# A change to a kernel

A Trainium2 kernel in raw Bass for eight cores. Each change is traced through the code before it is run; then its result is given, and at the end why.

## The inputs

The reference program's inputs, by name, type and shape, before any split over the cores:

~~~text
x: float32 [1, 2048, 256]
ctx_768: float32 [1, 1601, 192]
g_xattn: float32 [1]
g_ffn: float32 [1]
L0_xattn_Wq: float32 [256, 256]
L0_xattn_bq: float32 [256]
L0_xattn_Wk: float32 [192, 256]
L0_xattn_bk: float32 [256]
L0_xattn_Wv: float32 [192, 256]
L0_xattn_bv: float32 [256]
L0_xattn_Wo: float32 [256, 256]
L0_xattn_bo: float32 [256]
L0_ffn_router_W: float32 [2, 256, 6]
L0_ffn_router_b: float32 [2, 6]
L0_ffn_gate_bias: float32 [2, 6]
L0_ffn_exp_Wup: float32 [6, 256, 256]
L0_ffn_exp_bup: float32 [6, 256]
L0_ffn_exp_Wg: float32 [6, 256, 256]
L0_ffn_exp_bg: float32 [6, 256]
L0_ffn_exp_Wdown: float32 [6, 256, 256]
L0_ffn_exp_bdown: float32 [6, 256]
L0_ffn_share_Wup: float32 [256, 512]
L0_ffn_share_bup: float32 [512]
L0_ffn_share_Wg: float32 [256, 256]
L0_ffn_share_bg: float32 [256]
L0_ffn_share_Wdown: float32 [256, 256]
L0_ffn_share_bdown: float32 [256]
L0_ffn_norm_w: float32 [2, 256]
~~~

## The kernel

This version passes the check below. Parts that the changes do not touch are left out, as marked.

~~~python
from contextlib import ExitStack
import numpy as np
import concourse.bass as bass
from concourse import mybir
F32 = mybir.dt.float32
F32R = mybir.dt.float32r
ALU = mybir.AluOpType
ACT = mybir.ActivationFunctionType
AX = mybir.AxisListType
CORES = 8
P = 128
D = 256
C = D // P
NTOK = 2048
TOK = NTOK // CORES
TILES = TOK // P
DC = 192
DR = DC - P
KEYS = 1601
KPAD = KEYS + 1
KB = (KEYS + P - 1) // P
YN_HALF = (range(0, 7), range(7, KB))
SW = KEYS // 4
SB = [(0, SW), (SW, 2 * SW), (2 * SW, 3 * SW), (3 * SW, KPAD)]
TGRP = [range(0, 2), range(2, 6), range(6, 10), range(10, KB)]
NE = 6
ROUNDS = 2
UNITS = 2 + NE
SHARED = (1, 2)
DOWNS = UNITS - 1
DCOUNT = DOWNS - 1 + TILES
SCALE = 1.0 / float(np.sqrt(D // 8))
LN_EPS = 1e-5
RMS_EPS = 1e-6
A, B, E, A_LO = 0, 1, 2, 3
Y, YB, Y_LO, YE = 0, 1, 2, 3
PASSES = ((A, Y), (A_LO, Y), (A, Y_LO), (B, YB), (E, YE))
ONE_HI, ONE_LO = 64, 96
HI, LO = 0, 1
SUM_COL = DC
KW = 2 * P + DR
WQ = 0
WK = WQ + C * D
WV = WK + C * KW
WO = WV + C * D
WA = WO + C * D
WARM = 2 * P
ATT_PARTS = (slice(WQ, WK), slice(WK, WV), slice(WV, WO), slice(WO, WA))
MAT = C * D
WMATS = [3, 4] + [3] * (NE - 1)
WSETS = len(WMATS)
LATE_SETS = (5, 6)
BQ = 0
BU = BQ + C
BG = BU + C * UNITS
NCOL = BG + C * UNITS
R_RB = 0
R_GB = R_RB + NE * ROUNDS
R_G = R_GB + NE * ROUNDS
NROW = R_G + 2
W_HI, W_LO, W_HI2 = 0, 32, 64
TWO_HI, TWO_LO = 31, 96
LN_BANKS, Q_BANKS, Z_BANKS, VO_BANK = (0, 3), (1, 2), (0, 3, 1), 3
POOL_BLOCKS = 2
SCORE = ((4, 5, 6, 7), (0, 1, 2, 3))
U_BANK, UT_BANK, OUT_BANK = (4, 7), 5, (6, 4)
H_BANKS, G_BANKS, D_BANKS, R_BANK = (0, 1, 2), (3, 4), (5, 6), 7
XS_BANKS = (D_BANKS[0], G_BANKS[1])
WARM_START, WARM_GAP, WARM_NORM = 20, 3, 16
def weight_set(k):
    return k if k < SHARED[1] else k - 1
def up_mat(k):
    return 1 if k == SHARED[1] else 0
def gate_mat(k):
    return 2 if k in SHARED else 1
def down_mat(k):
    return 3 if k in SHARED else 2
def down_index(r, k):
    return DOWNS * r + (0 if k == 0 else k - 1)
def expert(k):
    return 0 if k == 0 else k - len(SHARED)
def late_unit(k):
    return 0 if k == 3 else k - 2
def wait(eng, sem, value):
    if value > 0:
        eng.wait_ge(sem, value)
def build(nc, x, ctxT, ctx, w_att, b_o, w_ffn, cols, rows, w_router, b_down, norm_rows, out):
    with ExitStack() as stack:
        place = [(nc.sbuf_base + 31) // 32 * 32]
        def at(name, shape, dt, offset):
            return nc.alloc_sbuf_tensor_at(name, shape, dt, offset=offset)
        def sb(name, shape, dt=F32):
            size = 4 * int(np.prod(shape[1:]))
            t = at(name, shape, dt, place[0])
            place[0] += (size + 31) // 32 * 32
            return t
        def sem(name):
            return stack.enter_context(nc.semaphore(name))
# ... lines 99 to 102 left out
        half = sb("half", [P, 1])
        tri = sb("tri", [P, NE, NE])
        tanh_g = sb("tanh_g", [P, 2])
        warm = sb("warm", [P, 1])
# ... lines 107 to 113 left out
        rsum = sb("rsum", [P, TILES])
        rsum2 = sb("rsum2", [P, TILES])
        rinv = sb("rinv", [P, TILES])
        scale_out = sb("scale_out", [P, TILES])
# ... lines 118 to 120 left out
        bn6 = sb("bn6", [P, 2, TILES, 6])
        mv = sb("mv", [P, 2, TILES, 2])
        var = sb("var", [P, 2, TILES])
        rstd = sb("rstd", [P, 2, TILES])
        sums = sb("sums", [P, TILES])
        root = sb("root", [P, TILES])
        rt_g = sb("rt_g", [P, TILES, NE])
        rt_b = sb("rt_b", [P, TILES, NE])
        rt_gt = sb("rt_gt", [P, TILES, NE, NE])
        rt_eq = sb("rt_eq", [P, TILES, NE, NE])
        rt_c = sb("rt_c", [P, TILES, NE])
        rt_s = sb("rt_s", [P, TILES])
        rt_w = sb("rt_w", [P, TILES, NE])
        rt_n = sb("rt_n", [P, TILES, NE])
        rt_wf = sb("rt_wf", [P, TILES, NE])
        x_in = sb("x_in", [P, TILES, D])
        u_low = at("u_low", [P, TILES, D], F32, place[0])
        x2 = sb("x2", [P, TILES, D])
        state = sb("state", [P, TILES, D])
# ... lines 140 to 157 left out
        w_hi, w_lo, w_raw = {}, {}, {}
        def place_set(s):
            w_hi[s] = sb(f"w_hi{s}", [P, WMATS[s] * MAT], F32R)
            w_raw[s] = at(f"w_raw{s}", [P, WMATS[s] * MAT], F32, place[0])
            w_lo[s] = sb(f"w_lo{s}", [P, WMATS[s] * MAT], F32R)
# ... lines 163 to 167 left out
        end = place[0]
# ... lines 169 to 177 left out
        end = place[0]
# ... lines 179 to 186 left out
        acc = sb("acc", [P, TILES, D + 1])
        sq = sb("sq", [P, TILES, D + 1])
        wT = sb("wT", [P, TOK], F32R)
        assert place[0] <= end, (place[0], end)
        assert end <= nc.sbuf_usable_end, (end, nc.sbuf_usable_end)
        ps = stack.enter_context(nc.psum_tensor("ps", [P, 8, 512], F32))
        ld_cols, ld_rows, ld_norm, ld_bo, ld_small = (sem(n) for n in (
            "ld_cols", "ld_rows", "ld_norm", "ld_bo", "ld_small"))
        ld_x = sem("ld_x")
        ld_wa = [sem(f"ld_wa{n}") for n in range(len(ATT_PARTS))]
        ld_y = [sem(f"ld_y{b}") for b in range(len(SB))]
        ld_yn = [sem(f"ld_yn{h}") for h in range(2)]
        ld_w = [sem(f"ld_w{s}") for s in range(WSETS)]
        out_done = sem("out_done")
        zeroed, ident_done, warm_done, pads_done, tri_done, half_done, one_rows, twos, small_hi, small_lo = (sem(n) for n in (
            "zeroed", "ident_done", "warm_done", "pads_done", "tri_done", "half_done", "one_rows", "twos", "small_hi", "small_lo"))
# ... lines 203 to 207 left out
        w_split_hi = [sem(f"w_split_hi{s}") for s in range(WSETS)]
        w_split_lo = [sem(f"w_split_lo{s}") for s in range(WSETS)]
        tanh_done = sem("tanh_done")
        ln_st, ln_ag, ln_var, ln_rs, ln_done, lnT_mm, lnT_hi, lnT_lo = (sem(n) for n in (
            "ln_st", "ln_ag", "ln_var", "ln_rs", "ln_done", "lnT_mm", "lnT_hi", "lnT_lo"))
        q_mm, q_act, q_dve, z_mm, z_act, z_dve = (sem(n) for n in ("q_mm", "q_act", "q_dve", "z_mm", "z_act", "z_dve"))
        wvo_mm, wvo_sum, wvo_act, wvo_dve = (sem(n) for n in ("wvo_mm", "wvo_sum", "wvo_act", "wvo_dve"))
        s_mm, s_max, s_max4, s_neg, s_exp = (sem(n) for n in ("s_mm", "s_max", "s_max4", "s_neg", "s_exp"))
        t_mm, t_act, t_dve = (sem(n) for n in ("t_mm", "t_act", "t_dve"))
        sum_done, inv_done, gate_done, u_part, u_mm, u_dve, uT_mm, uT_act, uT_dve, o_mm, o_x2 = (sem(n) for n in (
            "sum_done", "inv_done", "gate_done", "u_part", "u_mm", "u_dve", "uT_mm", "uT_act", "uT_dve", "o_mm", "o_x2"))
        xT_mm, xs_act, xs_dve = (sem(n) for n in ("xT_mm", "xs_act", "xs_dve"))
        h_mm, h_act, h_dve, g_mm, g_act, a_mul, a_sum, a_act, a_dve, a_pool, d_mm = (sem(n) for n in (
            "h_mm", "h_act", "h_dve", "g_mm", "g_act", "a_mul", "a_sum", "a_act", "a_dve", "a_pool", "d_mm"))
        y_dve = [sem(f"y_dve{t}") for t in range(TILES)]
        r_mm, r_chain, r_tanh, r_sig, r_ready, wT_mm, wT_act = (sem(n) for n in (
            "r_mm", "r_chain", "r_tanh", "r_sig", "r_ready", "wT_mm", "wT_act"))
        eps_done, sq_act, ms_pool, y_norm, e_w, f_dve = (sem(n) for n in (
            "eps_done", "sq_act", "ms_pool", "y_norm", "e_w", "f_dve"))
        def f(ap):
            return ap.bitcast(F32)
        def mat(m):
            return slice(m * MAT, m * MAT + MAT)
        def raw_block(b):
            lo, hi = SB[b]
            return y_raw[:, 2 * lo:2 * hi].rearrange("p (h n) -> p h n", h=2)
        def yn_half(v, h):
            return v[:, YN_HALF[h][0]:YN_HALF[h][-1] + 1, :]
        def turned(t):
            return ps[:, XS_BANKS[t], 0:D].rearrange("p (c n) -> p c n", c=C)
        def down_place(r, k, t):
            if k == UNITS - 1:
                return (H_BANKS[(UNITS * r + k - 1) % 3], G_BANKS[0])[t], 0
            return D_BANKS[down_index(r, k) % 2], t * D
        block = stack.enter_context(nc.Block())
# ... lines 243 to 275 left out
        def _(pool):
# ... lines 277 to 289 left out
            def ln_root(n, t):
                pool.wait_ge(ln_var, TILES * n + t + 1)
                nc.gpsimd.tensor_tensor(rstd[:, n, t:t + 1], var[:, n, t:t + 1], half[:], ALU.pow).then_inc(ln_rs, 1)
# ... lines 293 to 321 left out
            nc.gpsimd.tensor_tensor(by_half[:, 1], raw, f(wr[:]).rearrange("p u c h e -> p h (u c) e")[:, 0],
                                    ALU.subtract).then_inc(small_lo, 1)
            pool.wait_ge(small_lo, 1)
            nc.gpsimd.tensor_copy(bd[0:W_HI2, :], f(bd_hi[0:W_HI2, :])).then_inc(small_lo, 1)
            pool.wait_ge(small_lo, 2)
            nc.gpsimd.tensor_tensor(bd[W_HI2:P, :], bd_raw[W_HI2:P, :], f(bd_hi[W_HI2:P, :]), ALU.subtract).then_inc(small_lo, 1)
            pool.wait_ge(small_lo, 3)
            def set_low(s, m):
                pool.wait_ge(w_split_hi[s], m + 1)
                nc.gpsimd.tensor_tensor(w_lo[s][:, mat(m)], w_raw[s][:, mat(m)], f(w_hi[s][:, mat(m)]),
                                        ALU.subtract).then_inc(w_split_lo[s], 1)
            for m in range(WMATS[0]):
                set_low(0, m)
            set_low(2, 0)
            for t in range(TILES):
                ln_root(1, t)
            pool.wait_ge(u_mm, TILES)
            nc.gpsimd.memset(acc[:, :, D:D + 1], float(np.sqrt(D * RMS_EPS))).then_inc(eps_done, 1)
            set_low(2, 1)
            set_low(2, 2)
            for s in range(3, WSETS):
                for m in range(WMATS[s]):
                    set_low(s, m)
            def norm_root(r, t):
                pool.wait_ge(sq_act, TILES * r + t + 1)
                nc.gpsimd.tensor_tensor(root[:, t:t + 1], sums[:, t:t + 1], half[:], ALU.pow).then_inc(ms_pool, 1)
            for r in range(ROUNDS):
                m = down_index(r, UNITS - 1)
                pool.wait_ge(a_act, C * m + 1)
                nc.gpsimd.tensor_tensor(a_lo[:, m % 3, 0], aa[:, m % 2, 0], f(a_hi[:, m % 3, 0]), ALU.subtract).then_inc(a_pool, 1)
                for t in range(TILES):
                    if r:
# ... lines 354 to 356 left out
        def _(act):
            def weights_high(n):
                act.wait_ge(ld_wa[n], 16)
                nc.scalar.copy(wa_hi[:, ATT_PARTS[n]], wa_raw[:, ATT_PARTS[n]]).then_inc(wa_split_hi[n], 1)
            def context_high(b):
                lo, hi = SB[b]
                act.wait_ge(ld_y[b], 16)
                nc.scalar.copy(yk[:, Y:YB + 1, lo:hi], raw_block(b)).then_inc(y_hi[b], 1)
            def rows_high(h):
                act.wait_ge(ld_yn[h], 16)
                nc.scalar.copy(yn_half(yn[:, :, HI, :], h), yn_half(yn_raw[:, :, LO, :], h)).then_inc(yn_split_hi, 1)
            def set_high(s, m):
                act.wait_ge(ld_w[s], 16)
                nc.scalar.copy(w_hi[s][:, mat(m)], w_raw[s][:, mat(m)]).then_inc(w_split_hi[s], 1)
# ... lines 371 to 393 left out
            def exponent(t):
                act.wait_ge(s_neg, t + 1)
                first = SCORE[t][0]
                nc.scalar.activation(prob[t][:, 0:3 * SW].rearrange("p (b n) -> p b n", b=3), ps[:, first:first + 3, 0:SW],
                                     ACT.Exp, bias=negm[:, t:t + 1], scale=SCALE,
                                     accum_out=rsum[:, t:t + 1]).then_inc(s_exp, 1)
                nc.scalar.activation(prob[t][:, 3 * SW:KEYS], ps[:, first + 3, 0:KEYS - 3 * SW], ACT.Exp,
                                     bias=negm[:, t:t + 1], scale=SCALE,
                                     accum_out=rsum2[:, t:t + 1]).then_inc(s_exp, 1)
            def probs_high(t, i):
                n, k0 = len(TGRP[i]) * P, TGRP[i][0] * P
                act.wait_ge(t_mm, 4 * t + i + 1)
                nc.scalar.copy(pT_hi[t][:, k0:k0 + n], ps[:, SCORE[t][i], 0:n]).then_inc(t_act, 1)
            def values_high(t):
                act.wait_ge(uT_mm, t + 1)
                nc.scalar.copy(uT_hi[:, t], ps[:, UT_BANK, t * D:t * D + D].rearrange("p (c n) -> p c n", c=C)).then_inc(uT_act, 1)
            order = [(1, 0), (0, 0), (1, 1), (0, 1), (1, 2), (0, 2), (1, 3)]
            order += [(s, m) for s in range(2, WSETS) for m in range(WMATS[s])]
            exponent(0)
            act.wait_ge(wvo_sum, 1)
            nc.scalar.copy(wvo_hi[:], vo[:].rearrange("p (c n) -> p c n", c=C)).then_inc(wvo_act, 1)
            for i in range(4):
                probs_high(0, i)
            exponent(1)
            act.wait_ge(half_done, 1)
            nc.scalar.activation(warm[:], half[:], ACT.Silu)
            probs_high(1, 0)
            probs_high(1, 1)
            values_high(0)
            probs_high(1, 2)
            probs_high(1, 3)
            for s, m in order[0:7]:
                set_high(s, m)
            values_high(1)
            for s, m in order[7:13]:
                set_high(s, m)
            def input_high(r, t):
                act.wait_ge(xT_mm, TILES * r + t + 1)
                nc.scalar.copy(xT_hi[:, :, t * P:t * P + P], turned(t)).then_inc(xs_act, 1)
            def after_up(r, k):
                n = UNITS * r + k
                wait(act, g_mm, n - 1)
                act.wait_ge(h_mm, n + 1)
                for c in range(C):
                    nc.scalar.activation(h_hi[:, n % 2, c, :], ps[:, H_BANKS[n % 3], c * TOK:c * TOK + TOK], ACT.Identity,
                                         bias=colp[:, BU + C * k + c:BU + C * k + c + 1]).then_inc(h_act, 1)
            def after_gate(r, k):
                n = UNITS * r + k
                wait(act, a_mul, C * (n - 1))
                act.wait_ge(g_mm, n + 1)
                for c in range(C):
                    nc.scalar.activation(sg[:, n % 2, c, :], ps[:, G_BANKS[n % 2], c * TOK:c * TOK + TOK], ACT.Silu,
                                         bias=colp[:, BG + C * k + c:BG + C * k + c + 1]).then_inc(g_act, 1)
            def activated_high(r, k):
                n, m = UNITS * r + k, down_index(r, k)
                if m >= 3:
                    round_, unit = divmod(m - 3, DOWNS)
                    act.wait_ge(d_mm, DCOUNT * round_ + unit + 1 + (TILES - 1 if unit == DOWNS - 1 else 0))
                if k == UNITS - 1:
                    for c in range(C):
                        act.wait_ge(a_mul, C * n + c + 1)
                        nc.scalar.copy(a_hi[:, m % 3, c], aa[:, m % 2, c]).then_inc(a_act, 1)
                else:
                    if k == SHARED[1]:
                        act.wait_ge(a_sum, r + 1)
                    else:
                        act.wait_ge(a_mul, C * n + C)
                    nc.scalar.copy(a_hi[:, m % 3], aa[:, m % 2]).then_inc(a_act, C)
            def squares(r, t):
                act.wait_ge(eps_done, 1)
                act.wait_ge(y_dve[t], DOWNS * (r + 1))
                nc.scalar.activation(sq[:, t, :], acc[:, t, :], ACT.Square, scale=1.0 / float(np.sqrt(D)), accum_out=sums[:, t:t + 1]).then_inc(sq_act, 1)
            LATER = [18, 18, 19, 21, 21, 22, 22, 22, 22]
            for r in range(ROUNDS):
                for t in range(TILES):
                    input_high(r, t)
                if r == 0:
                    for s, m in order[13:16]:
                        set_high(s, m)
                after_up(r, 0)
                if r == 0:
                    for s, m in order[16:18]:
                        set_high(s, m)
                for k in range(UNITS):
                    if k == 4:
                        act.wait_ge(wT_mm, r + 1)
                        nc.scalar.copy(wT[:], ps[:, R_BANK, 0:TOK]).then_inc(wT_act, 1)
                    if k < UNITS - 1:
                        after_up(r, k + 1)
# ... lines 483 to 485 left out
                    if k == 1:
                        act.wait_ge(r_sig, r + 1)
                        nc.scalar.activation(rt_w[:], rt_w[:], ACT.Tanh, scale=0.5).then_inc(r_tanh, 1)
                    if k == 3:
                        activated_high(r, SHARED[1])
                    if k >= 3:
                        activated_high(r, k)
                    if r == 0:
                        for s, m in order[LATER[k]:LATER[k + 1]]:
                            set_high(s, m)
                for t in range(TILES):
                    squares(r, t)
        @block.vector
        def _(dve):
            nc.vector.memset(f(warm_rows[:]), 1.0).then_inc(warm_done, 1)
            for t in range(TILES):
                if t == 0:
                    dve.wait_ge(ld_x, 16)
                nc.vector.bn_stats(bn6[:, 0, t, :], x_in[:, t, :]).then_inc(ln_st, 1)
                dve.wait_ge(ln_st, t + 1)
                nc.vector.bn_aggr(mv[:, 0, t, :], bn6[:, 0, t, :]).then_inc(ln_ag, 1)
                dve.wait_ge(ln_ag, t + 1)
                nc.vector.tensor_scalar(var[:, 0, t:t + 1], mv[:, 0, t, 1:2], LN_EPS, None, ALU.add).then_inc(ln_var, 1)
            def weights_low(n):
                dve.wait_ge(wa_split_hi[n], 1)
                nc.vector.tensor_tensor(wa_lo[:, ATT_PARTS[n]], wa_raw[:, ATT_PARTS[n]], f(wa_hi[:, ATT_PARTS[n]]),
                                        ALU.subtract).then_inc(wa_split_lo[n], 1)
            def context_low(b):
                lo, hi = SB[b]
                dve.wait_ge(y_hi[b], 1)
                nc.vector.tensor_tensor(yk[:, Y_LO, lo:hi], raw_block(b)[:, 0], f(yk[:, Y, lo:hi]), ALU.subtract).then_inc(y_lo, 1)
            def set_low(s, m):
                dve.wait_ge(w_split_hi[s], m + 1)
                nc.vector.tensor_tensor(w_lo[s][:, mat(m)], w_raw[s][:, mat(m)], f(w_hi[s][:, mat(m)]),
                                        ALU.subtract).then_inc(w_split_lo[s], 1)
            for t in range(TILES):
                dve.wait_ge(ln_rs, t + 1)
                nc.vector.tensor_scalar(ln_xn[:, t, :], x_in[:, t, :], mv[:, 0, t, 0:1], rstd[:, 0, t:t + 1],
                                        ALU.subtract, ALU.mult).then_inc(ln_done, 1)
            weights_low(0)
            for c in range(C):
                dve.wait_ge(lnT_hi, c + 1)
                nc.vector.tensor_tensor(xT_lo[:, c, :], ps[:, LN_BANKS[c], 0:TOK], f(xT_hi[:, c, :]),
                                        ALU.subtract).then_inc(lnT_lo, 1)
            weights_low(1)
            dve.wait_ge(ld_cols, 16)
# ... lines 532 to 545 left out
            def bank_max(t, b):
                lo, hi = SB[b]
                dve.wait_ge(s_mm, 4 * t + b + 1)
                nc.vector.tensor_reduce(bmax[:, t, b:b + 1], ps[:, SCORE[t][b], 0:min(hi, KEYS) - lo], AX.X,
                                        ALU.max).then_inc(s_max, 1)
            def neg_max(t):
                dve.wait_ge(s_max, 4 * t + 4)
                nc.vector.tensor_reduce(rmax[:, t:t + 1], bmax[:, t, :], AX.X, ALU.max).then_inc(s_max4, 1)
                dve.wait_ge(s_max4, t + 1)
                nc.vector.tensor_scalar(negm[:, t:t + 1], rmax[:, t:t + 1], -SCALE, None, ALU.mult).then_inc(s_neg, 1)
            def probs_low(t, i):
                n, k0 = len(TGRP[i]) * P, TGRP[i][0] * P
                dve.wait_ge(t_act, 4 * t + i + 1)
                nc.vector.tensor_tensor(pT_lo[t][:, k0:k0 + n], ps[:, SCORE[t][i], 0:n], f(pT_hi[t][:, k0:k0 + n]),
                                        ALU.subtract).then_inc(t_dve, 1)
            def inverse(t):
                one = slice(t, t + 1)
                total = u32[:, t, SUM_COL:SUM_COL + 1]
                dve.wait_ge(s_exp, 2 * t + 2)
                if t == 0:
                    dve.wait_ge(zeroed, 6)
                    dve.wait_ge(tanh_done, 1)
                nc.vector.tensor_tensor(total, rsum[:, one], rsum2[:, one], ALU.add).then_inc(sum_done, 1)
                dve.wait_ge(sum_done, t + 1)
                nc.vector.reciprocal(rinv[:, one], total).then_inc(inv_done, 1)
                dve.wait_ge(inv_done, t + 1)
                nc.vector.tensor_tensor(scale_out[:, one], rinv[:, one], tanh_g[:, 0:1], ALU.mult).then_inc(gate_done, 1)
            def values(t):
                dve.wait_ge(u_mm, t + 1)
                nc.vector.tensor_copy(u_low[:, t, 0:DC], ps[:, U_BANK[t], DC:2 * DC]).then_inc(u_part, 1)
                dve.wait_ge(u_part, t + 1)
                nc.vector.tensor_tensor(u32[:, t, 0:DC], ps[:, U_BANK[t], 0:DC], u_low[:, t, 0:DC], ALU.add).then_inc(u_dve, 1)
            def values_low(t):
                dve.wait_ge(uT_act, t + 1)
                nc.vector.tensor_tensor(uT_lo[:, t], ps[:, UT_BANK, t * D:t * D + D].rearrange("p (c n) -> p c n", c=C),
                                        f(uT_hi[:, t]), ALU.subtract).then_inc(uT_dve, 1)
            def residual(t):
                dve.wait_ge(o_mm, t + 1)
                dve.wait_ge(gate_done, t + 1)
                nc.vector.scalar_tensor_tensor(out=x2[:, t, :], in0=ps[:, OUT_BANK[t], 0:D], scalar=scale_out[:, t:t + 1],
                                               in1=x_in[:, t, :], op0=ALU.mult, op1=ALU.add).then_inc(o_x2, 1)
                dve.wait_ge(o_x2, t + 1)
                nc.vector.bn_stats(bn6[:, 1, t, :], x2[:, t, :]).then_inc(ln_st, 1)
            def variance(t):
                dve.wait_ge(ln_st, TILES + t + 1)
                nc.vector.bn_aggr(mv[:, 1, t, :], bn6[:, 1, t, :]).then_inc(ln_ag, 1)
                dve.wait_ge(ln_ag, TILES + t + 1)
                nc.vector.tensor_scalar(var[:, 1, t:t + 1], mv[:, 1, t, 1:2], LN_EPS, None, ALU.add).then_inc(ln_var, 1)
            def normed(t):
                dve.wait_ge(ln_rs, TILES + t + 1)
                nc.vector.tensor_scalar(state[:, t, :], x2[:, t, :], mv[:, 1, t, 0:1], rstd[:, 1, t:t + 1],
                                        ALU.subtract, ALU.mult).then_inc(ln_done, 1)
            def rows_low():
                dve.wait_ge(yn_split_hi, 1)
                nc.vector.tensor_tensor(yn_half(yn[:, :, LO, :], 0), yn_half(yn_raw[:, :, LO, :], 0), f(yn_half(yn[:, :, HI, :], 0)),
                                        ALU.subtract).then_inc(yn_split_lo[0], 1)
            context_low(2)
            bank_max(0, 0)
# ... lines 604 to 624 left out
            nc.vector.tensor_tensor(wvo_lo[:], vo[:].rearrange("p (c n) -> p c n", c=C), f(wvo_hi[:]),
                                    ALU.subtract).then_inc(wvo_dve, 1)
            values(0)
            probs_low(1, 0)
            probs_low(1, 1)
            values_low(0)
            probs_low(1, 2)
            probs_low(1, 3)
            inverse(1)
            set_low(1, 0)
            values(1)
            residual(0)
            values_low(1)
            variance(0)
            residual(1)
            variance(1)
            normed(0)
            normed(1)
            def input_low(r, t):
                dve.wait_ge(xs_act, TILES * r + t + 1)
                nc.vector.tensor_tensor(xT_lo[:, :, t * P:t * P + P], turned(t), f(xT_hi[:, :, t * P:t * P + P]),
                                        ALU.subtract).then_inc(xs_dve, 1)
            def h_low(r, k):
                n = UNITS * r + k
                dve.wait_ge(h_act, C * n + C)
                for c in range(C):
                    nc.vector.scalar_tensor_tensor(out=h_lo[:, n % 2, c, :], in0=ps[:, H_BANKS[n % 3], c * TOK:c * TOK + TOK],
                                                   scalar=colp[:, BU + C * k + c:BU + C * k + c + 1],
                                                   in1=f(h_hi[:, n % 2, c, :]), op0=ALU.add, op1=ALU.subtract).then_inc(h_dve, 1)
            def activated(r, k):
                n, m = UNITS * r + k, down_index(r, k)
                if k != SHARED[0]:
                    wait(dve, a_dve, C * (m - 1))
                for c in range(C):
                    dve.wait_ge(g_act, C * n + c + 1)
                    dst = as0[:, c, :] if k == SHARED[0] else aa[:, m % 2, c, :]
                    nc.vector.scalar_tensor_tensor(out=dst, in0=ps[:, H_BANKS[n % 3], c * TOK:c * TOK + TOK],
                                                   scalar=colp[:, BU + C * k + c:BU + C * k + c + 1],
                                                   in1=sg[:, n % 2, c, :], op0=ALU.add, op1=ALU.mult).then_inc(a_mul, 1)
            def shared_sum(r):
                dve.wait_ge(a_mul, C * (UNITS * r + SHARED[1]) + C)
                m = down_index(r, SHARED[1])
                nc.vector.tensor_tensor(aa[:, m % 2], aa[:, m % 2], as0[:], ALU.add).then_inc(a_sum, 1)
            def activated_low(r, k):
                m = down_index(r, k)
                chunks = slice(1, C) if k == UNITS - 1 else slice(0, C)
                dve.wait_ge(a_act, C * m + C)
                nc.vector.tensor_tensor(a_lo[:, m % 3, chunks], aa[:, m % 2, chunks], f(a_hi[:, m % 3, chunks]),
                                        ALU.subtract).then_inc(a_dve, C)
            CHAIN = 12
            def link(instruction, r, step):
                instruction.then_inc(r_chain, 1)
                dve.wait_ge(r_chain, CHAIN * r + step)
            def selected(r):
                def per_tile(first):
                    return rowp[:, first + r * NE:first + r * NE + NE].unsqueeze(1).broadcast_to([P, TILES, NE])
                if r == 0:
                    dve.wait_ge(ld_rows, 16)
                    dve.wait_ge(tri_done, 1)
                dve.wait_ge(r_mm, TILES * (r + 1))
                gates = ps[:, R_BANK, 0:TILES * P].rearrange("p (t n) -> p t n", t=TILES)
                link(nc.vector.tensor_tensor(rt_g[:], gates[:, :, 0:NE], per_tile(R_RB), ALU.add), r, 1)
                link(nc.vector.tensor_tensor(rt_g[:], gates[:, :, NE:2 * NE], rt_g[:], ALU.add), r, 2)
                link(nc.vector.tensor_tensor(rt_b[:], rt_g[:], per_tile(R_GB), ALU.add), r, 3)
                mine = rt_b[:].unsqueeze(3).broadcast_to([P, TILES, NE, NE])
                other = rt_b[:].unsqueeze(2).broadcast_to([P, TILES, NE, NE])
                nc.vector.tensor_tensor(rt_gt[:], other, mine, ALU.is_gt).then_inc(r_chain, 1)
                link(nc.vector.tensor_tensor(rt_eq[:], other, mine, ALU.is_equal), r, 5)
                link(nc.vector.tensor_tensor(rt_eq[:], rt_eq[:], tri[:].unsqueeze(1).broadcast_to([P, TILES, NE, NE]), ALU.mult), r, 6)
            def gate_difference(r):
                link(nc.vector.tensor_tensor(rt_gt[:], rt_gt[:], rt_eq[:], ALU.add), r, 7)
                link(nc.vector.tensor_reduce(rt_n[:], rt_gt[:], AX.X, ALU.add), r, 8)
                link(nc.vector.scalar_tensor_tensor(out=rt_w[:], in0=rt_n[:], scalar=2.0, in1=rt_g[:],
                                                    op0=ALU.is_lt, op1=ALU.mult), r, 9)
                link(nc.vector.tensor_reduce(rt_s[:], rt_w[:], AX.X, ALU.add), r, 10)
                nc.vector.scalar_tensor_tensor(out=rt_w[:], in0=rt_g[:], scalar=2.0,
                                               in1=rt_s[:].unsqueeze(2).broadcast_to([P, TILES, NE]),
                                               op0=ALU.mult, op1=ALU.subtract).then_inc(r_sig, 1)
                nc.vector.tensor_scalar(rt_c[:], rt_n[:], 2.0, 0.5, ALU.is_lt, ALU.mult).then_inc(r_chain, 1)
            def route(r):
                dve.wait_ge(r_tanh, r + 1)
                dve.wait_ge(r_chain, CHAIN * r + CHAIN - 1)
                for t in range(TILES):
                    wait(dve, y_dve[t], DOWNS * r)
                nc.vector.scalar_tensor_tensor(out=rt_wf[:], in0=rt_w[:], scalar=1.0, in1=rt_c[:],
                                               op0=ALU.add, op1=ALU.mult).then_inc(r_chain, 1)
                dve.wait_ge(r_chain, CHAIN * r + CHAIN)
                if r == 0:
                    dve.wait_ge(twos, 2)
# ... lines 714 to 717 left out
            def accumulate(r, k, tiles=range(TILES)):
# ... lines 719 to 722 left out
                for t in tiles:
# ... lines 724 to 732 left out
                    if k == SHARED[1]:
                        nc.vector.tensor_tensor(acc[:, t, 0:D], part, acc[:, t, 0:D], ALU.add).then_inc(y_dve[t], 1)
                    else:
                        nc.vector.scalar_tensor_tensor(out=acc[:, t, 0:D], in0=part, scalar=rt_wf[:, t, expert(k):expert(k) + 1],
                                                       in1=before[:, t, 0:D], op0=ALU.mult, op1=ALU.add).then_inc(y_dve[t], 1)
            for r in range(ROUNDS):
                for t in range(TILES):
                    input_low(r, t)
                if r == 0:
                    for m in range(1, WMATS[1]):
                        set_low(1, m)
                h_low(r, 0)
                selected(r)
                for k in range(UNITS):
                    if k < UNITS - 1 and k != 3:
                        h_low(r, k + 1)
                    if k == SHARED[1]:
# ... lines 750 to 786 left out
        def _(pe):
            def passes(dst, pairs, start=False, stop=False):
                for i, (left, right) in enumerate(pairs):
                    last = nc.tensor.matmul(dst, left, right, start=(start and i == 0), stop=(stop and i == len(pairs) - 1))
                return last
            def with_moving_high(terms):
                return [pair for wh, wl, vh, vl in terms for pair in ((wh, vh), (wl, vh))]
            def with_moving_low(terms):
                return [(wh, vl) for wh, wl, vh, vl in terms]
            def with_stationary_high(terms):
                return [pair for wh, wl, vh, vl in terms for pair in ((wh, vh), (wh, vl))]
            def with_stationary_low(terms):
                return [(wl, vh) for wh, wl, vh, vl in terms]
            def halves(start, n):
                return wa_hi[:, start:start + n], wa_lo[:, start:start + n]
            def keep_warm(n, bank):
                for _ in range(n):
                    nc.tensor.matmul(ps[:, bank, 0:WARM], warm_rows[:, 0:P], warm_rows[:], start=True, stop=True)
# ... lines 805 to 822 left out
            def value_weights():
                pe.wait_ge(wa_split_lo[2], 1)
                pe.wait_ge(wa_split_lo[3], 1)
                for j in range(C):
                    terms = [halves(WV + c * D + j * P, P) + halves(WO + c * D, D) for c in range(C)]
                    m = passes(ps[:, VO_BANK, j * D:j * D + D], with_moving_high(terms) + with_moving_low(terms), start=True, stop=True)
                m.then_inc(wvo_mm, 1)
            def key_weights(part, c):
                start = WK + c * KW + {A: 0, B: P, E: P + DR}[part]
                return halves(start, P)
# ... lines 833 to 873 left out
            def prob_transposes(t):
                pe.wait_ge(pads_done, TILES)
                pe.wait_ge(s_exp, 2 * t + 2)
                for i, group in enumerate(TGRP):
                    for n, kb in enumerate(group):
                        m = nc.tensor.transpose(ps[:, SCORE[t][i], n * P:n * P + P], prob[t][:, kb * P:kb * P + P], ident[:])
                    m.then_inc(t_mm, 1)
            def value_product(t, i):
# ... lines 882 to 895 left out
                if i == len(TGRP) - 1:
                    m.then_inc(u_mm, 1)
            def value_transposes(t):
                pe.wait_ge(u_dve, t + 1)
                if t == 0:
                    pe.wait_ge(t_dve, 2)
                for c in range(C):
                    m = nc.tensor.transpose(ps[:, UT_BANK, t * D + c * P:t * D + c * P + P], u32[:, t, c * P:c * P + P], ident[:])
                m.then_inc(uT_mm, 1)
            def attention_out(t):
                pe.wait_ge(uT_act, t + 1)
                if t == 0:
                    pe.wait_ge(wvo_dve, 1)
                    pe.wait_ge(t_dve, 3)
                terms = [(uT_hi[:, t, c, :], uT_lo[:, t, c, :], wvo_hi[:, c, :], wvo_lo[:, c, :]) for c in range(C)]
                passes(ps[:, OUT_BANK[t], 0:D], with_stationary_high(terms), start=True)
                pe.wait_ge(uT_dve, t + 1)
                passes(ps[:, OUT_BANK[t], 0:D], with_stationary_low(terms), stop=True).then_inc(o_mm, 1)
            def input_transposes(r, t):
                if r == 0:
                    pe.wait_ge(ln_done, TILES + t + 1)
                    pe.wait_ge(t_dve, 4 * t + 4)
                else:
                    pe.wait_ge(y_norm, TILES * (r - 1) + t + 1)
                for c in range(C):
                    m = nc.tensor.transpose(ps[:, XS_BANKS[t], c * P:c * P + P], state[:, t, c * P:c * P + P], ident[:])
                m.then_inc(xT_mm, 1)
# ... lines 923 to 937 left out
            def w(s, m, c, e):
                start = (m * C + c) * D + e * P
                return w_hi[s][:, start:start + P], w_lo[s][:, start:start + P]
            def up(r, k):
# ... lines 942 to 949 left out
                for e in range(C):
# ... lines 951 to 953 left out
                    if k == 0:
                        pe.wait_ge(xs_dve, TILES * (r + 1))
                    m = passes(dst, with_moving_low(terms), stop=True)
                m.then_inc(h_mm, 1)
            def gate(r, k):
                n, s = UNITS * r + k, weight_set(k)
                if r == 0:
                    pe.wait_ge(w_split_lo[s], gate_mat(k) + 1)
                wait(pe, g_act, C * (n - 1))
                for e in range(C):
                    dst = ps[:, G_BANKS[n % 2], e * TOK:e * TOK + TOK]
                    terms = [w(s, gate_mat(k), c, e) + (h_hi[:, n % 2, c, :], h_lo[:, n % 2, c, :]) for c in range(C)]
                    pe.wait_ge(h_act, C * n + C)
                    passes(dst, with_moving_high(terms), start=True)
                    pe.wait_ge(h_dve, C * n + C)
                    m = passes(dst, with_moving_low(terms), stop=True)
                m.then_inc(g_mm, 1)
            def down(r, k):
                m, s = down_index(r, k), weight_set(k)
                if r == 0:
                    pe.wait_ge(w_split_lo[s], down_mat(k) + 1)
                if k < UNITS - 1:
                    for t in range(TILES):
# ... lines 977 to 998 left out
            def gates(t):
                return ps[:, R_BANK, t * P:t * P + 2 * NE]
            def gates_of_high(r, t):
                pe.wait_ge(xs_act, TILES * r + t + 1)
                if r == 0:
                    pe.wait_ge(small_lo, 1)
                else:
                    pe.wait_ge(wT_act, r)
                for c in range(C):
                    nc.tensor.matmul(gates(t), xT_hi[:, c, t * P:t * P + P], wr[:, r, c, :, :].rearrange("p h e -> p (h e)"),
                                     start=(c == 0), stop=False)
            def gates_of_low(r, t):
                pe.wait_ge(xs_dve, TILES * r + t + 1)
                for c in range(C):
                    m = nc.tensor.matmul(gates(t)[:, 0:NE], xT_lo[:, c, t * P:t * P + P], wr[:, r, c, HI, :],
                                         start=False, stop=(c == C - 1))
                m.then_inc(r_mm, 1)
            def router_weights(r):
                pe.wait_ge(r_ready, 2 * (r + 1))
                for t in range(TILES):
                    m = nc.tensor.transpose(ps[:, R_BANK, t * P:t * P + P], wp[:, t, :], ident[:])
                m.then_inc(wT_mm, 1)
# ... lines 1021 to 1040 left out
def kernel(**inputs):
# ... lines 1042 to 1044 left out
    def rows_by_partition(w):
        k = w.shape[0] // P
        return w.reshape(k, P, w.shape[1]).transpose(1, 0, 2).reshape(P, k * w.shape[1])
    def columns(v):
        return v.reshape(-1, C, P).transpose(2, 0, 1).reshape(P, -1)
# ... lines 1050 to 1083 left out
    args = [nc.dram_tensor(k, v.shape, mybir.dt.from_np(v.dtype), kind="ExternalInput").ap() for k, v in in_maps[0].items()]
    o = nc.dram_tensor("out", (TOK, D), F32, kind="ExternalOutput").ap()
# ... lines 1086 to 1089 left out
~~~

## The check

Each version is built for the chip and then run in the instruction-level simulator with its race detector on. The run must end, and the outputs must be finite and agree with the reference within bounds. A version can fail by a data race, a semaphore race, a deadlock, NaN or inf, wrong values, a read of memory that it has not written, or a refusal by the build. The simulator fills memory that was never written with NaN and refuses most reads of bytes that still belong to an earlier tile.

## Change 1, to the kernel above

~~~diff
--- before.py
+++ after.py
@@ -50,6 +50,9 @@
 WMATS = [3, 4] + [3] * (NE - 1)
 WSETS = len(WMATS)
 LATE_SETS = (5, 6)
+SPLIT_ORDER = [(0, 0), (1, 0), (0, 1), (1, 1), (1, 2), (2, 0), (3, 0), (2, 1), (0, 2), (4, 0), (3, 1), (1, 3),
+               (5, 0), (4, 1), (2, 2), (6, 0), (5, 1), (3, 2), (6, 1), (4, 2), (5, 2), (6, 2)]
+BEFORE_NORM = 6
 BQ = 0
 BU = BQ + C
 BG = BU + C * UNITS
@@ -126,7 +129,6 @@
         root = sb("root", [P, TILES])
         rt_g = sb("rt_g", [P, TILES, NE])
         rt_b = sb("rt_b", [P, TILES, NE])
-        rt_gt = sb("rt_gt", [P, TILES, NE, NE])
         rt_eq = sb("rt_eq", [P, TILES, NE, NE])
         rt_c = sb("rt_c", [P, TILES, NE])
         rt_s = sb("rt_s", [P, TILES])
@@ -190,6 +192,14 @@
         assert place[0] <= end, (place[0], end)
         assert end <= nc.sbuf_usable_end, (end, nc.sbuf_usable_end)
         ps = stack.enter_context(nc.psum_tensor("ps", [P, 8, 512], F32))
+        def router_part(first, square=False):
+            n = TILES * NE * (NE if square else 1)
+            part = ps[:, R_BANK, TOK + first:TOK + first + n]
+            if square:
+                return part.rearrange("p (t a b) -> p t a b", t=TILES, a=NE)
+            return part.rearrange("p (t a) -> p t a", t=TILES)
+        g_ps, b_ps = (router_part(TILES * NE * i) for i in range(2))
+        gt_ps, eq_ps = (router_part(TILES * NE * (2 + NE * i), True) for i in range(2))
         ld_cols, ld_rows, ld_norm, ld_bo, ld_small = (sem(n) for n in (
             "ld_cols", "ld_rows", "ld_norm", "ld_bo", "ld_small"))
         ld_x = sem("ld_x")
@@ -214,8 +224,8 @@
         wvo_mm, wvo_sum, wvo_act, wvo_dve = (sem(n) for n in ("wvo_mm", "wvo_sum", "wvo_act", "wvo_dve"))
         s_mm, s_max, s_max4, s_neg, s_exp = (sem(n) for n in ("s_mm", "s_max", "s_max4", "s_neg", "s_exp"))
         t_mm, t_act, t_dve = (sem(n) for n in ("t_mm", "t_act", "t_dve"))
-        sum_done, inv_done, gate_done, u_part, u_mm, u_dve, uT_mm, uT_act, uT_dve, o_mm, o_x2 = (sem(n) for n in (
-            "sum_done", "inv_done", "gate_done", "u_part", "u_mm", "u_dve", "uT_mm", "uT_act", "uT_dve", "o_mm", "o_x2"))
+        sum_done, inv_done, gate_done, u_part, u_mm, u_dve, uT_mm, uT_act, uT_dve, o_mm, o_x2, x2_kept = (sem(n) for n in (
+            "sum_done", "inv_done", "gate_done", "u_part", "u_mm", "u_dve", "uT_mm", "uT_act", "uT_dve", "o_mm", "o_x2", "x2_kept"))
         xT_mm, xs_act, xs_dve = (sem(n) for n in ("xT_mm", "xs_act", "xs_dve"))
         h_mm, h_act, h_dve, g_mm, g_act, a_mul, a_sum, a_act, a_dve, a_pool, d_mm = (sem(n) for n in (
             "h_mm", "h_act", "h_dve", "g_mm", "g_act", "a_mul", "a_sum", "a_act", "a_dve", "a_pool", "d_mm"))
@@ -233,6 +243,8 @@
             return y_raw[:, 2 * lo:2 * hi].rearrange("p (h n) -> p h n", h=2)
         def yn_half(v, h):
             return v[:, YN_HALF[h][0]:YN_HALF[h][-1] + 1, :]
+        def attended(t):
+            return ps[:, OUT_BANK[t], TOK:TOK + D]
         def turned(t):
             return ps[:, XS_BANKS[t], 0:D].rearrange("p (c n) -> p c n", c=C)
         def down_place(r, k, t):
@@ -330,18 +342,14 @@
                 pool.wait_ge(w_split_hi[s], m + 1)
                 nc.gpsimd.tensor_tensor(w_lo[s][:, mat(m)], w_raw[s][:, mat(m)], f(w_hi[s][:, mat(m)]),
                                         ALU.subtract).then_inc(w_split_lo[s], 1)
-            for m in range(WMATS[0]):
-                set_low(0, m)
-            set_low(2, 0)
+            for s, m in SPLIT_ORDER[:BEFORE_NORM]:
+                set_low(s, m)
             for t in range(TILES):
                 ln_root(1, t)
             pool.wait_ge(u_mm, TILES)
             nc.gpsimd.memset(acc[:, :, D:D + 1], float(np.sqrt(D * RMS_EPS))).then_inc(eps_done, 1)
-            set_low(2, 1)
-            set_low(2, 2)
-            for s in range(3, WSETS):
-                for m in range(WMATS[s]):
-                    set_low(s, m)
+            for s, m in SPLIT_ORDER[BEFORE_NORM:]:
+                set_low(s, m)
             def norm_root(r, t):
                 pool.wait_ge(sq_act, TILES * r + t + 1)
                 nc.gpsimd.tensor_tensor(root[:, t:t + 1], sums[:, t:t + 1], half[:], ALU.pow).then_inc(ms_pool, 1)
@@ -407,29 +415,33 @@
             def values_high(t):
                 act.wait_ge(uT_mm, t + 1)
                 nc.scalar.copy(uT_hi[:, t], ps[:, UT_BANK, t * D:t * D + D].rearrange("p (c n) -> p c n", c=C)).then_inc(uT_act, 1)
-            order = [(1, 0), (0, 0), (1, 1), (0, 1), (1, 2), (0, 2), (1, 3)]
-            order += [(s, m) for s in range(2, WSETS) for m in range(WMATS[s])]
+            def sets_high(first, end):
+                for s, m in SPLIT_ORDER[first:end]:
+                    set_high(s, m)
             exponent(0)
             act.wait_ge(wvo_sum, 1)
             nc.scalar.copy(wvo_hi[:], vo[:].rearrange("p (c n) -> p c n", c=C)).then_inc(wvo_act, 1)
             for i in range(4):
                 probs_high(0, i)
+            sets_high(0, 2)
             exponent(1)
-            act.wait_ge(half_done, 1)
-            nc.scalar.activation(warm[:], half[:], ACT.Silu)
             probs_high(1, 0)
             probs_high(1, 1)
             values_high(0)
             probs_high(1, 2)
             probs_high(1, 3)
-            for s, m in order[0:7]:
-                set_high(s, m)
+            sets_high(2, 3)
+            act.wait_ge(half_done, 1)
+            nc.scalar.activation(warm[:], half[:], ACT.Silu)
+            sets_high(3, 5)
             values_high(1)
-            for s, m in order[7:13]:
-                set_high(s, m)
+            sets_high(5, 11)
             def input_high(r, t):
                 act.wait_ge(xT_mm, TILES * r + t + 1)
                 nc.scalar.copy(xT_hi[:, :, t * P:t * P + P], turned(t)).then_inc(xs_act, 1)
+            def keep_attended(t):
+                act.wait_ge(o_x2, t + 1)
+                nc.scalar.copy(x2[:, t, :], attended(t)).then_inc(x2_kept, 1)
             def after_up(r, k):
                 n = UNITS * r + k
                 wait(act, g_mm, n - 1)
@@ -463,17 +475,17 @@
                 act.wait_ge(eps_done, 1)
                 act.wait_ge(y_dve[t], DOWNS * (r + 1))
                 nc.scalar.activation(sq[:, t, :], acc[:, t, :], ACT.Square, scale=1.0 / float(np.sqrt(D)), accum_out=sums[:, t:t + 1]).then_inc(sq_act, 1)
-            LATER = [18, 18, 19, 21, 21, 22, 22, 22, 22]
+            LATER = [14, 15, 17, 18, 19, 20, 21, 22, 22]
             for r in range(ROUNDS):
                 for t in range(TILES):
                     input_high(r, t)
                 if r == 0:
-                    for s, m in order[13:16]:
-                        set_high(s, m)
+                    for t in range(TILES):
+                        keep_attended(t)
+                    sets_high(11, 13)
                 after_up(r, 0)
                 if r == 0:
-                    for s, m in order[16:18]:
-                        set_high(s, m)
+                    sets_high(13, 14)
                 for k in range(UNITS):
                     if k == 4:
                         act.wait_ge(wT_mm, r + 1)
@@ -491,8 +503,7 @@
                     if k >= 3:
                         activated_high(r, k)
                     if r == 0:
-                        for s, m in order[LATER[k]:LATER[k + 1]]:
-                            set_high(s, m)
+                        sets_high(LATER[k], LATER[k + 1])
                 for t in range(TILES):
                     squares(r, t)
         @block.vector
@@ -514,10 +525,6 @@
                 lo, hi = SB[b]
                 dve.wait_ge(y_hi[b], 1)
                 nc.vector.tensor_tensor(yk[:, Y_LO, lo:hi], raw_block(b)[:, 0], f(yk[:, Y, lo:hi]), ALU.subtract).then_inc(y_lo, 1)
-            def set_low(s, m):
-                dve.wait_ge(w_split_hi[s], m + 1)
-                nc.vector.tensor_tensor(w_lo[s][:, mat(m)], w_raw[s][:, mat(m)], f(w_hi[s][:, mat(m)]),
-                                        ALU.subtract).then_inc(w_split_lo[s], 1)
             for t in range(TILES):
                 dve.wait_ge(ln_rs, t + 1)
                 nc.vector.tensor_scalar(ln_xn[:, t, :], x_in[:, t, :], mv[:, 0, t, 0:1], rstd[:, 0, t:t + 1],
@@ -565,11 +572,11 @@
                 if t == 0:
                     dve.wait_ge(zeroed, 6)
                     dve.wait_ge(tanh_done, 1)
-                nc.vector.tensor_tensor(total, rsum[:, one], rsum2[:, one], ALU.add).then_inc(sum_done, 1)
+                nc.vector.tensor_scalar(total, rsum[:, one], rsum2[:, one], None, ALU.add).then_inc(sum_done, 1)
                 dve.wait_ge(sum_done, t + 1)
                 nc.vector.reciprocal(rinv[:, one], total).then_inc(inv_done, 1)
                 dve.wait_ge(inv_done, t + 1)
-                nc.vector.tensor_tensor(scale_out[:, one], rinv[:, one], tanh_g[:, 0:1], ALU.mult).then_inc(gate_done, 1)
+                nc.vector.tensor_scalar(scale_out[:, one], rinv[:, one], tanh_g[:, 0:1], None, ALU.mult).then_inc(gate_done, 1)
             def values(t):
                 dve.wait_ge(u_mm, t + 1)
                 nc.vector.tensor_copy(u_low[:, t, 0:DC], ps[:, U_BANK[t], DC:2 * DC]).then_inc(u_part, 1)
@@ -582,10 +589,10 @@
             def residual(t):
                 dve.wait_ge(o_mm, t + 1)
                 dve.wait_ge(gate_done, t + 1)
-                nc.vector.scalar_tensor_tensor(out=x2[:, t, :], in0=ps[:, OUT_BANK[t], 0:D], scalar=scale_out[:, t:t + 1],
+                nc.vector.scalar_tensor_tensor(out=attended(t), in0=attended(t), scalar=scale_out[:, t:t + 1],
                                                in1=x_in[:, t, :], op0=ALU.mult, op1=ALU.add).then_inc(o_x2, 1)
                 dve.wait_ge(o_x2, t + 1)
-                nc.vector.bn_stats(bn6[:, 1, t, :], x2[:, t, :]).then_inc(ln_st, 1)
+                nc.vector.bn_stats(bn6[:, 1, t, :], attended(t)).then_inc(ln_st, 1)
             def variance(t):
                 dve.wait_ge(ln_st, TILES + t + 1)
                 nc.vector.bn_aggr(mv[:, 1, t, :], bn6[:, 1, t, :]).then_inc(ln_ag, 1)
@@ -593,7 +600,7 @@
                 nc.vector.tensor_scalar(var[:, 1, t:t + 1], mv[:, 1, t, 1:2], LN_EPS, None, ALU.add).then_inc(ln_var, 1)
             def normed(t):
                 dve.wait_ge(ln_rs, TILES + t + 1)
-                nc.vector.tensor_scalar(state[:, t, :], x2[:, t, :], mv[:, 1, t, 0:1], rstd[:, 1, t:t + 1],
+                nc.vector.tensor_scalar(state[:, t, :], attended(t), mv[:, 1, t, 0:1], rstd[:, 1, t:t + 1],
                                         ALU.subtract, ALU.mult).then_inc(ln_done, 1)
             def rows_low():
                 dve.wait_ge(yn_split_hi, 1)
@@ -631,7 +638,6 @@
             probs_low(1, 2)
             probs_low(1, 3)
             inverse(1)
-            set_low(1, 0)
             values(1)
             residual(0)
             values_low(1)
@@ -671,7 +677,7 @@
                 dve.wait_ge(a_act, C * m + C)
                 nc.vector.tensor_tensor(a_lo[:, m % 3, chunks], aa[:, m % 2, chunks], f(a_hi[:, m % 3, chunks]),
                                         ALU.subtract).then_inc(a_dve, C)
-            CHAIN = 12
+            CHAIN = 13
             def link(instruction, r, step):
                 instruction.then_inc(r_chain, 1)
                 dve.wait_ge(r_chain, CHAIN * r + step)
@@ -684,20 +690,21 @@
                 dve.wait_ge(r_mm, TILES * (r + 1))
                 gates = ps[:, R_BANK, 0:TILES * P].rearrange("p (t n) -> p t n", t=TILES)
                 link(nc.vector.tensor_tensor(rt_g[:], gates[:, :, 0:NE], per_tile(R_RB), ALU.add), r, 1)
-                link(nc.vector.tensor_tensor(rt_g[:], gates[:, :, NE:2 * NE], rt_g[:], ALU.add), r, 2)
-                link(nc.vector.tensor_tensor(rt_b[:], rt_g[:], per_tile(R_GB), ALU.add), r, 3)
-                mine = rt_b[:].unsqueeze(3).broadcast_to([P, TILES, NE, NE])
+                link(nc.vector.tensor_tensor(g_ps, gates[:, :, NE:2 * NE], rt_g[:], ALU.add), r, 2)
+                nc.vector.tensor_tensor(b_ps, g_ps, per_tile(R_GB), ALU.add).then_inc(r_chain, 1)
+                link(nc.vector.tensor_tensor(rt_b[:], g_ps, per_tile(R_GB), ALU.add), r, 4)
+                mine = b_ps.unsqueeze(3).broadcast_to([P, TILES, NE, NE])
                 other = rt_b[:].unsqueeze(2).broadcast_to([P, TILES, NE, NE])
-                nc.vector.tensor_tensor(rt_gt[:], other, mine, ALU.is_gt).then_inc(r_chain, 1)
-                link(nc.vector.tensor_tensor(rt_eq[:], other, mine, ALU.is_equal), r, 5)
-                link(nc.vector.tensor_tensor(rt_eq[:], rt_eq[:], tri[:].unsqueeze(1).broadcast_to([P, TILES, NE, NE]), ALU.mult), r, 6)
+                nc.vector.tensor_tensor(gt_ps, other, mine, ALU.is_gt).then_inc(r_chain, 1)
+                link(nc.vector.tensor_tensor(eq_ps, other, mine, ALU.is_equal), r, 6)
+                link(nc.vector.tensor_tensor(rt_eq[:], eq_ps, tri[:].unsqueeze(1).broadcast_to([P, TILES, NE, NE]), ALU.mult), r, 7)
             def gate_difference(r):
-                link(nc.vector.tensor_tensor(rt_gt[:], rt_gt[:], rt_eq[:], ALU.add), r, 7)
-                link(nc.vector.tensor_reduce(rt_n[:], rt_gt[:], AX.X, ALU.add), r, 8)
-                link(nc.vector.scalar_tensor_tensor(out=rt_w[:], in0=rt_n[:], scalar=2.0, in1=rt_g[:],
-                                                    op0=ALU.is_lt, op1=ALU.mult), r, 9)
-                link(nc.vector.tensor_reduce(rt_s[:], rt_w[:], AX.X, ALU.add), r, 10)
-                nc.vector.scalar_tensor_tensor(out=rt_w[:], in0=rt_g[:], scalar=2.0,
+                link(nc.vector.tensor_tensor(rt_eq[:], gt_ps, rt_eq[:], ALU.add), r, 8)
+                link(nc.vector.tensor_reduce(rt_n[:], rt_eq[:], AX.X, ALU.add), r, 9)
+                link(nc.vector.scalar_tensor_tensor(out=rt_w[:], in0=rt_n[:], scalar=2.0, in1=g_ps,
+                                                    op0=ALU.is_lt, op1=ALU.mult), r, 10)
+                link(nc.vector.tensor_reduce(rt_s[:], rt_w[:], AX.X, ALU.add), r, 11)
+                nc.vector.scalar_tensor_tensor(out=rt_w[:], in0=g_ps, scalar=2.0,
                                                in1=rt_s[:].unsqueeze(2).broadcast_to([P, TILES, NE]),
                                                op0=ALU.mult, op1=ALU.subtract).then_inc(r_sig, 1)
                 nc.vector.tensor_scalar(rt_c[:], rt_n[:], 2.0, 0.5, ALU.is_lt, ALU.mult).then_inc(r_chain, 1)
@@ -738,9 +745,6 @@
             for r in range(ROUNDS):
                 for t in range(TILES):
                     input_low(r, t)
-                if r == 0:
-                    for m in range(1, WMATS[1]):
-                        set_low(1, m)
                 h_low(r, 0)
                 selected(r)
                 for k in range(UNITS):
@@ -908,9 +912,9 @@
                     pe.wait_ge(wvo_dve, 1)
                     pe.wait_ge(t_dve, 3)
                 terms = [(uT_hi[:, t, c, :], uT_lo[:, t, c, :], wvo_hi[:, c, :], wvo_lo[:, c, :]) for c in range(C)]
-                passes(ps[:, OUT_BANK[t], 0:D], with_stationary_high(terms), start=True)
+                passes(attended(t), with_stationary_high(terms), start=True)
                 pe.wait_ge(uT_dve, t + 1)
-                passes(ps[:, OUT_BANK[t], 0:D], with_stationary_low(terms), stop=True).then_inc(o_mm, 1)
+                passes(attended(t), with_stationary_low(terms), stop=True).then_inc(o_mm, 1)
             def input_transposes(r, t):
                 if r == 0:
                     pe.wait_ge(ln_done, TILES + t + 1)
@@ -960,6 +964,8 @@
                 if r == 0:
                     pe.wait_ge(w_split_lo[s], gate_mat(k) + 1)
                 wait(pe, g_act, C * (n - 1))
+                if n == 1:
+                    pe.wait_ge(x2_kept, TILES)
                 for e in range(C):
                     dst = ps[:, G_BANKS[n % 2], e * TOK:e * TOK + TOK]
                     terms = [w(s, gate_mat(k), c, e) + (h_hi[:, n % 2, c, :], h_lo[:, n % 2, c, :]) for c in range(C)]
~~~

### Trace

1. The diff, hunk by hunk.
- `SPLIT_ORDER` (22 pairs) and `BEFORE_NORM = 6` replace the old order.
- `rt_gt` in SBUF goes. `g_ps, b_ps, gt_ps, eq_ps` become views of bank 7 from column 256.
- `x2_kept` is a new semaphore. `attended(t)` is columns 256:512 of bank 6 (t=0) or bank 4 (t=1).
- Pool: all low splits follow `SPLIT_ORDER`, six before `ln_root(1, t)`.
- ACT: high splits are regrouped, the Silu warm-up moves, `keep_attended` copies PSUM to `x2`, and `LATER` changes.
- DVE: `set_low` is removed, and two tiny multiplies/adds become `tensor_scalar`. `residual`, `bn_stats` and `normed` use `attended(t)`. The router chain uses PSUM and `CHAIN = 13`.
- PE: `attention_out` writes `attended(t)`, and gate n=1 waits for `x2_kept`.

2. Does `SPLIT_ORDER` cover every matrix once? `WMATS` is 3,4,3,3,3,3,3, which sums to 22. The list gives set 0 at positions 0,2,8; set 1 at 1,3,4,11; set 2 at 5,7,14; set 3 at 6,10,17; set 4 at 9,13,19; set 5 at 12,16,20; set 6 at 15,18,21. Each set is in rising m, so `w_split_hi[s] >= m + 1` names the right matrix. The ACT slices are 0:2, 2:3, 3:5, 5:11, 11:13, 13:14, then 14 to 22 through `LATER`, with no gap.

3. Can Pool and ACT block each other? Pool needs positions 0 to 5 before `ln_root(1, t)`. ACT emits position 5 after `values_high(1)`, which needs `uT_mm >= 2`, and that follows DVE `values(1)`. None of these needs `ln_rs` of the second norm. ACT's later `input_high(0, 0)` needs `ln_done >= 3`, hence `ln_rs >= 3`, after Pool's sixth split; ACT has passed position 5 by then. The removed DVE splits of set 1 are on Pool now. `down(0, 2)` needs `w_split_lo[1] >= 4`, given by position 11, whose high half is issued before `after_up(0, 0)`. Position 12, set 5, moves ahead of `after_up(0, 0)`. The trigger of its late load is among the left-out lines, so no verdict is built on it.

4. Router layout. `TILES * NE` is 12. `g_ps` is columns 256:268, `b_ps` 268:280, `gt_ps` 280:352, `eq_ps` 352:424. They are disjoint and inside 512. The gates use columns 0:12 and 128:140, and the `wp` transposes use 0:256. A later `first_mm` clears bits over the bank but no data, so the DVE-written columns keep their values.

5. Are the router operands legal? The Trainium skill's PSUM page allows a VectorE instruction one tensor input from PSUM. Step 2 has `gates` plus SBUF `rt_g`. Both adds after it have `g_ps` plus `rowp`. The comparisons take SBUF `rt_b` and PSUM `b_ps`. Then come `eq_ps` with `tri`, `gt_ps` with `rt_eq`, and `rt_n` with `g_ps`. Each has exactly one PSUM input, and every PSUM write is fp32. `residual` has `attended(t)` and SBUF `x_in`. The new pointer scalars `rsum2` and `tanh_g` are SBUF columns.

6. Chain counts. Increments are: rt_g 1, g_ps 2, b_ps 3, rt_b 4, gt 5, eq 6, masked 7, sum 8, rt_n 9, rt_w 10, rt_s 11, rt_c 12, rt_wf 13. The link waits are 1, 2, 4, 6, 7, 8, 9, 10, 11. `route` waits for `CHAIN * r + 12` and then `+ 13`. Round 1 starts from 13 and its first link waits for 14. The count agrees. `b_ps` and `rt_b` are both complete at value 4 before the comparisons. The router PE transposes wait for `r_ready`, and the round-1 gates wait for `wT_act`.

7. `attended` on the PE side. Bank 6 held SCORE[0][2], and `t_dve >= 3` closes it. Bank 4 held `U_BANK[0]`, whose DVE reads end at `u_dve` 1, waited for in `value_transposes(0)`. `attended(1)` stays live until `keep_attended(1)`. `input_transposes(0, 1)` writes bank 4, columns 0:256, after `ln_done >= 4`, so `normed(1)` has finished and the columns are disjoint. The next printed PE write to bank 4 is gate n=1, closed by `pe.wait_ge(x2_kept, TILES)`.

8. `x2` aliases `u_low`. The last `u_low` read is in `values(1)`, ending at `u_dve` 2. PE waits for that before `uT_mm` 2, which ACT waits for in `values_high(1)`. The ACT writes to `x2` come later. Its reader is among the left-out lines. A down product passes through `h_act`, issued on ACT's FIFO queue behind the copies. This is probably ordered, but the reader's own waits are not printed.

9. Which engines touch bank 4 while `keep_attended(1)` runs? ACT's queue is:
- `input_high(0, 0)`, bank 5, giving `xs_act` 1
- `input_high(0, 1)`, bank 4 columns 0:256, giving `xs_act` 2
- `keep_attended(0)`, bank 6
- `keep_attended(1)`, bank 4 columns 256:512

DVE's queue is `normed(1)`, `input_low(0, 0)` on bank 5 after `xs_act >= 1`, then `input_low(0, 1)`, which reads `turned(1)`, `ps[:, XS_BANKS[1], 0:D]`, bank 4, after `xs_act >= 2`.

10. Is the pair ordered? `keep_attended(1)` waits only for `o_x2 >= 2`, met long before. `input_low(0, 1)` increments `xs_dve`, which ACT does not wait for between `input_high(0, 1)` and the copy. DVE does not wait for `x2_kept`; in the printed lines only PE does. So neither direction has an edge. Both start from `xs_act` 2: DVE at once or after `input_low(0, 0)`, ACT after one copy of 256 columns. By the cycle formulas of the Trainium skill's VectorE page, that copy takes about (172 + 256) / 1.2 = 357 ns, and the DVE subtraction about (120 + 256) / 0.96 = 392 ns. Overlap is plausible on the ordinary schedule.

11. Do two reads of disjoint columns matter? The Trainium skill's PSUM page says that ScalarE and VectorE reading one bank and quadrant together raise `PSUM_COLLISION`, even at disjoint columns, and that readers mostly get wrong data. Both accesses cover all 128 partitions. The surrounding code keeps such pairs apart: `h_low` waits for both chunks with `C * n + C` because both lie in one bank, while the per-chunk split of the first norm uses separate `LN_BANKS`. The suspicion stays open as a bank conflict between ACT and DVE on bank 4.

12. The same question for the other accesses. `keep_attended(0)` on bank 6 follows `xT_mm` 2, hence `ln_done` 4, so `normed(0)` is over. `residual(1)` on bank 4 runs beside ACT accesses to bank 5 or SBUF. The wT copy on bank 7 follows `wT_mm`, after the DVE router reads. No second pair appears.

13. Weighing. Counts, operand rules and slot reuse hold. The fault that stands is the missing edge between `keep_attended(1)` and `input_low(0, 1)` on bank 4, met early in round 0. The doubt is whether the detector reports a read against a read in one bank. The unprinted ordering of the `x2` reader is a weaker risk of the same class. The forecast is a data race by PSUM bank conflict.

Verdict before the run: it fails with a data race (chance of passing: 40 in 100).

### Result

The version failed with a data race.

~~~text
PsumBankConflict: PSUM bank conflict (core 0): DVE READ(ps) and the earlier Activation READ(ps) both use PSUM bank 4, partitions 0-31, and nothing orders them: the earlier instruction is Activation instruction #49 and engine DVE is only synchronized with Activation instructions through #47.
Prior Instruction I-400 : ACT TensorCopy wait:S[o_x2]>=2 out=[dt.float32@x2_87_set+256:[[512, 128], [1, 256]]] in=[dt.float32@ps_set+2304:[[4096, 128], [1, 256]]]  update:S[x2_kept]++1
Current Instruction I-761 : DVE TensorTensor wait:S[xs_act]>=2 out=[dt.float32r@xT_lo_106_set+128:[[512, 128], [256, 2], [1, 128]]] in=[dt.float32@ps_set+2048:[[4096, 128], [1, 256]], dt.float32@xT_hi_105_set+128:[[512, 128], [256, 2], [1, 128]]] op=AluOpType.subtract  update:S[xs_dve]++1
~~~

## Trying a fix

Steps 9 to 11 found this fault. I-400 is `keep_attended(1)` on ACT, I-761 is `input_low(0, 1)` on DVE, and both read bank 4. `xs_act` 2 orders DVE only through ACT #47, not #49. DVE must wait for `x2_kept` 2 before `turned(1)`.

~~~diff
--- before.py
+++ after.py
@@ -649,4 +649,6 @@
             def input_low(r, t):
                 dve.wait_ge(xs_act, TILES * r + t + 1)
+                if r == 0 and t == TILES - 1:
+                    dve.wait_ge(x2_kept, TILES)
                 nc.vector.tensor_tensor(xT_lo[:, :, t * P:t * P + P], turned(t), f(xT_hi[:, :, t * P:t * P + P]),
                                         ALU.subtract).then_inc(xs_dve, 1)
~~~

The new wait puts the DVE read of bank 4 after both ACT copies. It cannot close a cycle: the copies need only `xT_mm` 2 and `o_x2` 2, both reached from work ahead of `input_low` on DVE. It also orders later DVE readers of `x2`. The count of 2 is final. What remains is the left-out load trigger of set 5, now needed before `after_up(0, 0)`, and any conflict that the first one hid. A pass is more likely than not. Chance of passing: 80 in 100.

The patched version passed the check.

The pass confirms that the wait closes the bank 4 conflict and that no deadlock or second fault follows; the patched version was not run on a chip. The patch cures the fault and gives up overlap of the second subtraction with the copies. "DVE must wait" is too strong: an edge from that subtraction to the copy would also do. The forecast's doubt about set 5 rested on left-out lines.

## Why change 1 failed

The message names the pair, and step 11 gives the rule: two engines may not use one bank and quadrant together, two reads at disjoint columns included. Before the change DVE's `residual` wrote the sum to `x2` in SBUF, so ACT's only read of bank 4 here was `input_high(0, 1)`, which `xs_act` orders. On a chip overlapping reads would raise the collision error and mostly return wrong data; whether they overlap here was not run.

The trace in hindsight. The forecast was right. Steps 9 and 10 decided it, with the right two instructions, bank and missing edge in both directions.

Step 5 holds: every instruction that it lists has exactly one PSUM input. The two reductions in the chain, of `rt_eq` into `rt_n` and of `rt_w` into `rt_s`, are not in its list and read only SBUF. The legality finding stands.

The result settles step 13's doubt: the detector does report two reads of one bank. The patched version keeps the router layout and the `x2` alias, so it has no fault there that the check finds. Step 8 rested on left-out lines. The overlap estimate in step 10 was not run.

To carry over. When a result is moved into unused columns of a PSUM bank and a second engine copies it out later, check that copy against every access by another engine to the same bank and 32-partition quadrant, whatever the columns and reads included. Semaphores must order each such pair one way or the other, directly or through other instructions.
